# A change to a kernel

A Trainium2 kernel in raw Bass. Each change is traced through the code before it is run; then its result is given, and at the end why.

## The inputs

From the reference program:

~~~python
kernel_name = 'mk_adj_resnorm_d1_adj_r2_e5d22d'
_drawn_inputs = setup_inputs
def setup_inputs(seed: int=0):
    np.random.seed(seed)
    _w = jnp.asarray
    def _rec_inputs():
        import jax
        import jax.numpy as jnp
        _gk = jax.random.key(seed)
        x = 0.0002141 + 1 * jax.random.normal(jax.random.fold_in(_gk, 1), (128, 64, 384), jnp.float32)
        _a = jax.random.bernoulli(jax.random.fold_in(_gk, 2), 0.125, (128, 64, 64))
        _a = jnp.logical_or(_a, jnp.swapaxes(_a, -1, -2))
        _a = jnp.logical_or(_a, jnp.eye(64, dtype=bool))
        adj = _a.astype(jnp.int32)
        return (x, adj)
    x, adj = _rec_inputs()
    def _L0_gnn_setup():
        import jax, jax.numpy as jnp
        import numpy as np
        B, S, HID, DEP, DS, NTYPES = (8, 128, 384, 64, 384, 45)
        NEG = -1000000000.0
        key = jax.random.key(seed)
        ks = jax.random.split(key, 10)
        sc = lambda fan_in: 1.0 / np.sqrt(fan_in)
        return {'h': jax.random.normal(ks[0], (B, S, HID), dtype=jnp.float32), 'dep_type_matrix': jax.random.randint(ks[1], (B, S, S), 0, NTYPES), 'dep_emb_table': jax.random.normal(ks[2], (NTYPES, DEP), dtype=jnp.float32), 'W1_w': jax.random.normal(ks[3], (HID + DEP, DS), dtype=jnp.float32) * sc(HID + DEP), 'W1_b': jnp.zeros((DS,), dtype=jnp.float32), 'W2_w': jax.random.normal(ks[4], (HID + DEP, DS), dtype=jnp.float32) * sc(HID + DEP), 'W2_b': jnp.zeros((DS,), dtype=jnp.float32), 'gcn_w': jax.random.normal(ks[5], (HID, HID), dtype=jnp.float32) * sc(HID), 'gcn_b': jnp.zeros((HID,), dtype=jnp.float32), 'Wo_w': jax.random.normal(ks[6], (DS, HID), dtype=jnp.float32) * sc(DS), 'Wo_b': jnp.zeros((HID,), dtype=jnp.float32)}
    _L0_gnn_all = _L0_gnn_setup()
    _L0_gnn_in = {k: v for k, v in _L0_gnn_all.items() if k in ('dep_emb_table', 'W1_w', 'W1_b', 'W2_w', 'W2_b', 'gcn_w', 'gcn_b', 'Wo_w', 'Wo_b')}
    del _L0_gnn_all
    return {'x': x, 'adj': adj, 'L0_gnn_dep_emb_table': _L0_gnn_in['dep_emb_table'], 'L0_gnn_W1_w': _L0_gnn_in['W1_w'], 'L0_gnn_W1_b': _L0_gnn_in['W1_b'], 'L0_gnn_W2_w': _L0_gnn_in['W2_w'], 'L0_gnn_W2_b': _L0_gnn_in['W2_b'], 'L0_gnn_gcn_w': _L0_gnn_in['gcn_w'], 'L0_gnn_gcn_b': _L0_gnn_in['gcn_b'], 'L0_gnn_Wo_w': _L0_gnn_in['Wo_w'], 'L0_gnn_Wo_b': _L0_gnn_in['Wo_b']}
def setup_inputs(seed=0):
    import zlib
    import numpy as np
    out = dict(_drawn_inputs(seed))
    spreads = {'L0_gnn_W1_b': (0.0, 0.1),
     'L0_gnn_W2_b': (0.0, 0.1),
     'L0_gnn_gcn_b': (0.0, 0.1),
     'L0_gnn_Wo_b': (0.0, 0.1)}
    factors = {}
    for name, (base, spread) in spreads.items():
        noise = np.random.default_rng([zlib.crc32(name.encode()), seed]).standard_normal(out[name].shape)
        drawn = base * np.exp(spread * noise) if base else spread * noise
        out[name] = jnp.asarray(drawn.astype(out[name].dtype))
    for name, factor in factors.items():
        out[name] = (out[name] * factor).astype(out[name].dtype)
    return out
~~~

## The kernel

This version passes the check below. Parts that the changes do not touch are left out, as marked.

~~~python
from contextlib import ExitStack
import concourse.bass as bass
from concourse import mybir
F32 = mybir.dt.float32
F32R = mybir.dt.float32r
I32 = mybir.dt.int32
ALU = mybir.AluOpType
ACT = mybir.ActivationFunctionType
AX_X = mybir.AxisListType.X
AX_XY = mybir.AxisListType.XY
P = 128
SQUARE = 32
NEG = 1.0e9
EPS = 1e-5
WARM_UP = 384, 384, 192
SHARE = 256
def gnn_layernorm_kernel(nc, x, x_t, adj, adj_t, edge, biases, w1_t, w2_t, gcn_w, wo_w, wo_b, out):
    HID, TOKENS = x_t.shape
    NODES = adj.shape[2]
    EDIM, NTYPES = edge.shape[0], edge.shape[1] - 2 * HID
    C = HID // P
    PAIRS = 4
    GT = PAIRS * P
    GROUPS = TOKENS // GT
    HALVES = PAIRS // 2
    MIX = PAIRS * NODES
    LAST = GROUPS - 1
    assert 2 * NODES == P and GROUPS % 2 == 0 and GROUPS >= 4
    x_rows = x.rearrange("b n d -> (b n) d").rearrange("(g q p) d -> g p q d", q=PAIRS, p=P)
    out_rows = out.rearrange("b n d -> (b n) d").rearrange("(g q p) d -> g p q d", q=PAIRS, p=P)
    xt_cols = x_t.rearrange("(c p) (g t) -> g p c t", p=P, t=GT)
    adj_rows = adj.rearrange("(g n e) i j -> g e i n j", e=2, n=PAIRS)
    x_pair = x.rearrange("b n d -> (b n) d").rearrange("(m p) d -> m p d", p=P)
# ... lines 34 to 37 left out
    with ExitStack() as ctx:
        def sb(name, shape, dt=F32):
            return ctx.enter_context(nc.sbuf_tensor(name, shape, dt))
        def sem(name):
            return ctx.enter_context(nc.semaphore(name))
        xt_hi = sb("xt_hi", [P, 2, C, GT], F32R)
        xt_lo = sb("xt_lo", [P, 2, C, GT], F32R)
        wo_hi = sb("wo_hi", [P, C, HID], F32R)
        wo_lo = sb("wo_lo", [P, C, HID], F32R)
        z_hi = sb("z_hi", [P, C, GT], F32R)
        z_lo = sb("z_lo", [P, C, GT], F32R)
        sb("gap0", [P, 48])
        m_hi = sb("m_hi", [P, C, HID], F32R)
        m_lo = sb("m_lo", [P, C, HID], F32R)
        hs_hi = sb("hs_hi", [P, C, GT], F32R)
        hs_lo = sb("hs_lo", [P, C, GT], F32R)
        gcn_hi = sb("gcn_hi", [P, C, HID], F32R)
        gcn_lo = sb("gcn_lo", [P, C, HID], F32R)
# ... lines 56 to 72 left out
        k_sb = sb("k_sb", [P, 1])
        xt_sb = sb("xt_sb", [P, 2, C, GT])
        x_sb = sb("x_sb", [P, 2, PAIRS, HID])
        adj_sb = sb("adj_sb", [P, 2, PAIRS, NODES], I32)
        neg_sb = sb("neg_sb", [P, 2, PAIRS, NODES])
        gt_sb = sb("gt_sb", [P, C, GT])
        less_sb = sb("less_sb", [P, C, GT])
        u_row = sb("u_row", [P, HID])
        xu_row = sb("xu_row", [P, PAIRS])
# ... lines 82 to 111 left out
        u_all = sb("u_all", [P, C, NTYPES])
        r_all = sb("r_all", [P, C, NTYPES])
        k_all = sb("k_all", [P, NTYPES])
        xu_sb = sb("xu_sb", [P, NTYPES])
        xr_sb = sb("xr_sb", [P, NTYPES])
        onehot = sb("onehot", [P, NODES, NTYPES])
        pick_u = sb("pick_u", [P, NODES])
        pick_r = sb("pick_r", [P, P])
        edges = sb("edges", [P, NODES])
        u_sb = sb("u_sb", [P, C])
        u_hi = sb("u_hi", [P, HID], F32R)
        u_lo = sb("u_lo", [P, HID], F32R)
        products = onehot[:].rearrange("p m t -> p (m t)")[:, 0:PAIRS * HID].rearrange("p (q d) -> p q d", d=HID)
        banks = ctx.enter_context(nc.psum_tensor("banks", [P, 8, 512], F32))
        bank = [banks[:, i, :] for i in range(8)]
        score = bank[0]
        SCORE0_BANK = bank[0], bank[7]
        GEMM_BANK = [bank[2], bank[3], bank[1]]
        PROJ_BANK = bank[4:7]
        PROJ1_BANK = bank[1:4]
        M_BANK = bank[4:7]
        U_BANK = bank[7]
        C_BANK = bank[3]
        C_WIDTH = 32
        WARM_BANK = bank[3]
        MIX_BANK = ((4, 4, 6), (5, 5, 7))
        BLOCKS = 0, 2, 1
        K_AT = C * NODES
        edge_loaded = [sem(f"edge_loaded{i}") for i in range(2)]
        emb_ready = sem("emb_ready")
        pair_zero = sem("pair_zero")
        bias_loaded = sem("bias_loaded")
        w12_loaded = [sem(f"w12_loaded{c}") for c in range(C)]
        gcn_loaded = sem("gcn_loaded")
        wob_loaded = sem("wob_loaded")
        wo_loaded = sem("wo_loaded")
        xt0_loaded = sem("xt0_loaded")
        xt_loaded = [sem(f"xt_loaded{i}") for i in range(2)]
        x_loaded = [sem(f"x_loaded{i}") for i in range(2)]
        y_loaded = [sem(f"y_loaded{i}") for i in range(2)]
        y_last_loaded = sem("y_last_loaded")
        adj_loaded = [sem(f"adj_loaded{i}") for i in range(2)]
        stored = [sem(f"stored{i}") for i in range(2)]
        max_zero = sem("max_zero")
        adjmax = sem("adjmax")
        rowmax_ready = sem("rowmax_ready")
        rowmax_mm = sem("rowmax_mm")
        allmax_ready = sem("allmax_ready")
        general_ready = sem("general_ready")
        ident_zero = sem("ident_zero")
        ident_ready = sem("ident_ready")
        warm_zero = sem("warm_zero")
        zero_column = sem("zero_column")
        attn_zero = sem("attn_zero")
        ones_ready = sem("ones_ready")
        c_mm = sem("c_mm")
        ngb_ready = sem("ngb_ready")
        c12_sb_ready = sem("c12_sb_ready")
        c2_ready = sem("c2_ready")
        c1_ready = sem("c1_ready")
        xt0_hi = sem("xt0_hi")
        xt0_lo = sem("xt0_lo")
        m_mm = sem("m_mm")
        m_hi_ready = sem("m_hi_ready")
        m_lo_ready = sem("m_lo_ready")
        rk_mm = sem("rk_mm")
        rk_ready = sem("rk_ready")
        gcn_hi_ready = sem("gcn_hi_ready")
        gcn_lo_ready = sem("gcn_lo_ready")
        u_mm = sem("u_mm")
        u_ready = sem("u_ready")
        u_sb_ready = sem("u_sb_ready")
        u_hi_ready = sem("u_hi_ready")
        u_diag_ready = sem("u_diag_ready")
        wo_hi_ready = sem("wo_hi_ready")
        wo_lo_ready = sem("wo_lo_ready")
        xhi = sem("xhi")
        xlo = sem("xlo")
        negm = sem("negm")
        xb = sem("xb")
        proj_mm = sem("proj_mm")
        gt_ready = sem("gt_ready")
        score_mm = sem("score_mm")
        gemm_mm = sem("gemm_mm")
        mix_part = sem("mix_part")
        xu_ready = sem("xu_ready")
        srow_ready = sem("srow_ready")
        score_half = sem("score_half")
        masked_half = sem("masked_half")
        masked = sem("masked")
        expd = sem("expd")
        normed = sem("normed")
        turned = sem("turned")
        at_ready = sem("at_ready")
        mix_begun = sem("mix_begun")
        mix_mm = sem("mix_mm")
        zhi = sem("zhi")
        zlo = sem("zlo")
        hshi = sem("hshi")
        less_ready = sem("less_ready")
        hslo = sem("hslo")
        out_mm = sem("out_mm")
        added = sem("added")
        statd = sem("statd")
        aggrd = sem("aggrd")
        veps_ready = sem("veps_ready")
        rstd_ready = sem("rstd_ready")
        y_ready = sem("y_ready")
        nmr_ready = sem("nmr_ready")
        y_end = sem("y_end")
        veps_end = sem("veps_end")
        nmean_ready = sem("nmean_ready")
        centred = sem("centred")
        tail_ready = sem("tail_ready")
        kinds_ready = sem("kinds_ready")
        zero_ready = sem("zero_ready")
        c_all_mm = sem("c_all_mm")
        c_all_ready = sem("c_all_ready")
        c12_ready = sem("c12_ready")
        tables_mm = sem("tables_mm")
        tables_ready = sem("tables_ready")
        pair_xt_loaded = sem("pair_xt_loaded")
        pair_x_loaded = sem("pair_x_loaded")
# ... lines 235 to 254 left out
        def is_general(eng):
            eng.wait_ge(general_ready, 1)
            return eng.value_load(general[0:1, 0:1], min_val=0, max_val=1) > 0
        def f32(ap):
            return ap.bitcast(F32)
        def out_bank(g, q):
            if static(g, LAST - 2) and HALVES <= q:
                return bank[(3, 2)[q - HALVES]]
            if static(g, LAST - 1):
                return bank[(3, 1, 6, 7)[q]]
            if static(g, LAST):
                return bank[(3, 1, 2, 4)[q]]
            return bank[(1, 2, 3, 1)[q]]
        def gemm_bank(g):
            return [bank[2], bank[4], bank[5]] if static(g, LAST) else GEMM_BANK
        def column(g, q):
            return q + PAIRS * max(g - (LAST - 2), 0) if isinstance(g, int) else q
        def y_home(g, slot):
            if static(g, LAST):
                return xt_sb[:, 0].rearrange("p c t -> p (c t)").rearrange("p (q d) -> p q d", d=HID)
            return y_sb[:, slot]
        def hs_home(g):
            return (xt_hi[:, 0], xt_lo[:, 0]) if static(g, LAST - 1) else (hs_hi, hs_lo)
        def mixed(f):
            at, b0, b1 = MIX * (f % 2), MIX_BANK[0][f], MIX_BANK[1][f]
            halves = banks[:, b0:b1 + 1, at:at + MIX]
            return halves.rearrange("p h (q n) -> p h q n", n=NODES)
        def by_graph(row):
            return row.rearrange("p (q h n) -> p h q n", h=2, n=NODES)
        def run(eng, body):
            body(0, 0)
            body(1, 1)
            with eng.Fori(0, (GROUPS - 4) // 2) as i:
                body(2 * i + 2, 0)
                body(2 * i + 3, 1)
            body(LAST - 1, 0)
            body(LAST, 1)
        def static(g, n):
            return isinstance(g, int) and g == n
        def before(g, n):
            return not isinstance(g, int) or g < n
        def half(g, slot):
            return g // 2 if isinstance(g, int) else (g - slot) // 2
        STORES = [HALVES * (GROUPS // 2), HALVES * (GROUPS // 2 - 1) + PAIRS + 1]
        block = ctx.enter_context(nc.Block())
        @block.sync
        def _(sp):
            def load_adj(g, slot):
                for e in range(2):
                    sp.dma_start(adj_sb[e * NODES:(e + 1) * NODES, slot], adj_rows[g][e]).then_inc(adj_loaded[slot], 16)
# ... lines 305 to 308 left out
            for c in range(1, C):
                sp.dma_start(w2t_sb[:, c, 0:HID], w2_t[c * P:(c + 1) * P]).then_inc(w12_loaded[c], 16)
            sp.dma_start(xt_sb[:, 0, :, 0:GT // 2], xt_cols[0][:, :, 0:GT // 2]).then_inc(xt0_loaded, 16)
            sp.dma_start(xt_sb[:, 0, :, GT // 2:GT], xt_cols[0][:, :, GT // 2:GT]).then_inc(xt_loaded[0], 16)
            sp.dma_start(xt_sb[:, 1], xt_cols[1]).then_inc(xt_loaded[1], 16)
            sp.dma_start(x_sb[:, 0], x_rows[0]).then_inc(x_loaded[0], 16)
            load_adj(0, 0)
# ... lines 316 to 322 left out
            def body(g, par):
# ... lines 324 to 326 left out
                if before(g, GROUPS - 2):
                    sp.wait_ge(score_mm, g + 1)
                    sp.wait_ge(xlo, g + 1)
                    sp.dma_start(xt_sb[:, par], xt_cols[g + 2]).then_inc(xt_loaded[par], 16)
                    sp.wait_ge(masked, 3 * (g + 1))
                    sp.wait_ge(adjmax, g + 1)
# ... lines 333 to 361 left out
            with sp.If(again):
                sp.sem_inc(pair_stored, 1)
                with sp.Fori(0, TOKENS // P) as n:
                    sp.wait_ge(pair_stored, 1 + 16 * n)
                    sp.dma_start(xt_sb[:, 0, :, 0:P], xt_pair[n]).then_inc(pair_xt_loaded, 16)
                    sp.dma_start(x_sb[:, 0, 0, :], x_pair[n]).then_inc(pair_x_loaded, 16)
                    sp.dma_start(adj_sb[:, 0, 0, :], adj_pair[n]).then_inc(pair_adj_loaded, 16)
# ... lines 369 to 373 left out
        def _(pe):
            def three(acc, a_hi, a_lo, b_hi, b_lo, first, last):
                pe.matmul(acc, a_hi, b_hi, start=first, stop=False)
                pe.matmul(acc, a_hi, b_lo, start=False, stop=False)
                return pe.matmul(acc, a_lo, b_hi, start=False, stop=last)
            def proj(g, par, into=PROJ_BANK, parts=range(C * C)):
                for part in parts:
                    f, c = part // C, part % C
                    fs = slice(f * P, (f + 1) * P)
                    mm = three(into[f][:, 0:GT], m_hi[:, c, fs], m_lo[:, c, fs],
                               xt_hi[:, par, c, :], xt_lo[:, par, c, :], c == 0, c == C - 1)
                    if c == C - 1:
                        mm.then_inc(proj_mm, 1)
            def score_stage(g, par):
                pe.wait_ge(gt_ready, C * (g + 1))
                for n in range(PAIRS):
# ... lines 390 to 395 left out
                    for c in range(C):
                        for e in range(2):
                            ts = slice(n * P + e * NODES, n * P + (e + 1) * NODES)
                            mm = pe.matmul(into[e * NODES:(e + 1) * NODES, n * NODES:(n + 1) * NODES],
                                           gt_sb[:, c, ts], xt_sb[:, par, c, ts], start=(c == 0), stop=(c == C - 1))
                mm.then_inc(score_mm, 1)
            def gemm(g):
                for f in range(C):
# ... lines 404 to 408 left out
                    for n, c in enumerate(BLOCKS):
                        if f == 0:
                            pe.wait_ge(zlo, C * g + n + 1)
                        mm = three(gemm_bank(g)[f][:, 0:GT], gcn_hi[:, c, fs], gcn_lo[:, c, fs],
                                   z_hi[:, c, :], z_lo[:, c, :], n == 0, n == C - 1)
                    mm.then_inc(gemm_mm, 1)
# ... lines 415 to 421 left out
                def pass_of(*streams):
                    for q in range(PAIRS):
                        for f, h in streams:
                            at = MIX * (f % 2)
                            rows = slice(h * NODES, (h + 1) * NODES)
                            for e in range(2):
                                mm = pe.matmul(
                                    bank[MIX_BANK[h][f]][e * NODES:(e + 1) * NODES, at + q * NODES:at + (q + 1) * NODES],
                                    x_sb[rows, par, q, f * P + e * NODES:f * P + (e + 1) * NODES],
                                    at_sb[rows, q * NODES:(q + 1) * NODES], start=True, stop=True)
                    return mm
# ... lines 433 to 450 left out
            def warm(n):
                pe.matmul(WARM_BANK[:, 0:n], zero[:].to_broadcast([P, P]), zero[:].to_broadcast([P, n]),
                          start=True, stop=True)
# ... lines 454 to 456 left out
            def m_stage(c, blocks=range(C)):
                pe.wait_ge(w12_loaded[c], 32)
                for d in blocks:
                    mm = pe.matmul(M_BANK[d][:, 0:HID + 1], w1t_sb[:, c, d * P:(d + 1) * P], w2t_sb[:, c, :],
                                   start=(c == 0), stop=(c == C - 1))
                    if c == C - 1:
                        mm.then_inc(m_mm, 1)
            def r_stage(d):
                for c in range(C):
                    for e in range(2):
                        at = d * P + e * NODES
                        pe.matmul(score[e * NODES:(e + 1) * NODES, d * NODES:(d + 1) * NODES],
                                  w2t_sb[:, c, at:at + NODES], c1_sb[:, c:c + 1].to_broadcast([P, NODES]),
                                  start=(c == 0), stop=(c == C - 1))
# ... lines 471 to 538 left out
            with pe.If(is_general(pe)):
# ... lines 540 to 556 left out
                mm.then_inc(tables_mm, 1)
                pe.wait_ge(tables_ready, 1)
                with pe.Fori(0, TOKENS // P) as n:
                    pe.wait_ge(pair_xt_loaded, 16 * (n + 1))
                    for f in range(C):
                        for c in range(C):
                            for part in (m_hi, m_lo):
                                pe.matmul(bank[1][:, f * P:(f + 1) * P], f32(part[:, c, f * P:(f + 1) * P]),
                                          xt_sb[:, 0, c, 0:P], start=(c == 0 and part is m_hi),
                                          stop=(c == C - 1 and part is m_lo))
                    for acc, table in ((bank[2][:, 0:HID], gcn_sb), (bank[3][:, 0:NTYPES], u_all),
                                       (bank[4][:, 0:NTYPES], r_all)):
                        for c in range(C):
                            mm = pe.matmul(acc, xt_sb[:, 0, c, 0:P], table[:, c, :],
                                           start=(c == 0), stop=(c == C - 1))
                    mm.then_inc(pair_x_mm, 1)
                    pe.wait_ge(pair_x_ready, n + 1)
                    for c in range(C):
                        pe.matmul(score[:, 0:P], gt_sb[:, c, 0:P], xt_sb[:, 0, c, 0:P], start=(c == 0), stop=False)
                    pe.wait_ge(pair_pick, 6 * n + 3)
                    pe.matmul(score[:, 0:P], pick_r[:], ident[:], start=False, stop=True).then_inc(pair_score_mm, 1)
                    pe.wait_ge(pair_attn, n + 1)
                    pe.transpose(score[:, P:2 * P], attn[:, 0, :], ident[:]).then_inc(pair_turn_mm, 1)
                    pe.wait_ge(pair_at_ready, n + 1)
                    for f in range(C):
                        mm = pe.matmul(bank[5][:, f * P:(f + 1) * P], x_sb[:, 1, 0, f * P:(f + 1) * P],
                                       at_sb[:, 0:P], start=True, stop=True)
                    mm.then_inc(pair_mix_mm, 1)
                    pe.wait_ge(pair_hs_ready, n + 1)
                    for c in range(C):
                        mm = pe.matmul(bank[6][:, 0:HID], hs_sb[:, c, 0:P], wo_sb[:, c, :],
                                       start=(c == 0), stop=(c == C - 1))
                    mm.then_inc(pair_out_mm, 1)
        @block.scalar
        def _(act):
            act.dma_start(w1t_sb[:, 0], w1_t[0:P]).then_inc(w12_loaded[0], 16)
            act.dma_start(edge_sb[0:EDIM], edge[:, 0:NTYPES + HID]).then_inc(edge_loaded[0], 16)
            act.dma_start(bias_sb[:], biases).then_inc(bias_loaded, 16)
            for c in range(1, C):
                act.dma_start(w1t_sb[:, c], w1_t[c * P:(c + 1) * P]).then_inc(w12_loaded[c], 16)
            def split_x(g, slot):
                act.wait_ge(xt_loaded[slot], 16 * (half(g, slot) + 1))
                act.copy(xt_hi[:, slot], xt_sb[:, slot]).then_inc(xhi, 1)
            def project_out(g, of=PROJ_BANK, parts=range(C)):
                for f in parts:
                    act.wait_ge(proj_mm, C * g + f + 1)
                    act.activation(gt_sb[:, f, :], of[f][:, 0:GT], ACT.Identity,
                                   bias=r_sb[:, f:f + 1]).then_inc(gt_ready, 1)
            def row_terms(g):
                act.wait_ge(xu_ready, g + 1)
                act.activation(srow[:], xu_row[:], ACT.Identity, bias=k_sb[:, 0:1]).then_inc(srow_ready, 1)
            def normalise_last(g, slot, n, pairs):
                act.wait_ge(nmr_ready, n)
                for q in pairs:
                    at = column(g, q)
                    a = act.activation(y_home(g, slot)[:, q, :], y_home(g, slot)[:, q, :], ACT.Identity,
                                       bias=nmr[:, at:at + 1], scale=rstd[:, at:at + 1])
                a.then_inc(y_end, 1)
            act.wait_ge(xt0_loaded, 16)
            for c in range(C):
                act.copy(xt_hi[:, 0, c, 0:GT // 2], xt_sb[:, 0, c, 0:GT // 2]).then_inc(xt0_hi, 1)
            act.wait_ge(xt_loaded[0], 16)
            act.copy(xt_hi[:, 0, :, GT // 2:GT], xt_sb[:, 0, :, GT // 2:GT]).then_inc(xhi, 1)
            for d in range(C):
                act.wait_ge(m_mm, d + 1)
                act.copy(m_hi[:, d, :], M_BANK[d][:, 0:HID]).then_inc(m_hi_ready, 1)
            split_x(1, 1)
            act.wait_ge(gcn_loaded, 16)
            act.copy(gcn_hi[:], gcn_sb[:]).then_inc(gcn_hi_ready, 1)
            act.wait_ge(rk_ready, 2)
            project_out(0)
            row_terms(0)
            act.wait_ge(wo_loaded, 16)
            act.copy(wo_hi[:], wo_sb[:]).then_inc(wo_hi_ready, 1)
            def weigh(g):
                if static(g, 0):
                    act.wait_ge(masked_half, 3)
                else:
                    act.wait_ge(masked, 3 * (g + 1))
                for q in range(PAIRS):
                    if static(g, 0) and q == HALVES:
                        act.wait_ge(masked, 3)
                    a = act.activation(prob[:, q, :], rel[:, q, :], ACT.Exp, bias=nmax[:, q:q + 1],
                                       accum_out=psum_row[:, q:q + 1])
                a.then_inc(expd, 1)
            def split_z(g):
                act.wait_ge(mix_part, g + 1)
                for n, f in enumerate(BLOCKS):
                    if n == 1:
                        act.wait_ge(mix_mm, g + 1)
                    elif n == C - 1:
                        act.wait_ge(zlo, C * g + 1)
                    act.copy(by_graph(z_hi[:, f, :]), mixed(f)).then_inc(zhi, 1)
            def hidden(g):
                if static(g, 0):
                    act.wait_ge(ngb_ready, 1)
                else:
                    act.wait_ge(hslo, C * g)
                for f in range(C):
                    act.wait_ge(gemm_mm, C * g + f + 1)
                    act.activation(hs_home(g)[0][:, f, :], gemm_bank(g)[f][:, 0:GT], ACT.Relu,
                                   bias=gb_sb[:, f:f + 1]).then_inc(hshi, 1)
                    act.wait_ge(hshi, C * g + f + 1)
                    act.activation(less_sb[:, f, :], f32(hs_home(g)[0][:, f, :]), ACT.Identity,
                                   bias=ngb_sb[:, f:f + 1]).then_inc(less_ready, 1)
            def body(g, par):
                if static(g, 0):
                    weigh(g)
                    project_out(1, PROJ1_BANK)
                    return
                split_z(g - 1)
                if static(g, 1):
                    row_terms(g)
                    split_x(g + 1, 1 - par)
                weigh(g)
                hidden(g - 1)
                if before(g, LAST - 1):
                    split_x(g + 2, par)
                if before(g, LAST):
                    project_out(g + 1)
                    row_terms(g + 1)
                else:
                    split_z(g)
                    normalise_last(LAST - 2, 1, 1, (0, 1))
# ... lines 681 to 695 left out
            with act.If(is_general(act)):
                with act.Fori(0, TOKENS // P) as n:
# ... lines 698 to 700 left out
                    act.wait_ge(pair_turn_mm, n + 1)
                    act.copy(at_sb[:, 0:P], score[:, P:2 * P]).then_inc(pair_at_ready, 1)
                    act.wait_ge(pair_mix_mm, n + 1)
                    for f in range(C):
                        a = act.activation(hs_sb[:, f, 0:P], bank[5][:, f * P:(f + 1) * P], ACT.Relu,
                                           bias=gb_sb[:, f:f + 1])
                    a.then_inc(pair_hs_ready, 1)
        @block.vector
        def _(dve):
            def row_products(g, slot):
                dve.wait_ge(x_loaded[slot], 16 * (half(g, slot) + 1))
                if not static(g, 0):
                    dve.wait_ge(srow_ready, g)
                for q in range(PAIRS):
                    a = dve.scalar_tensor_tensor(products[:, q, :], x_sb[:, slot, q, :], 1.0, u_row[:], ALU.mult, ALU.mult,
                                                 accum_out=xu_row[:, q:q + 1])
                a.then_inc(xu_ready, 1)
            def add_x(g, slot, q):
                if q == 0:
                    dve.wait_ge(xb, g + 1)
                dve.wait_ge(out_mm, PAIRS * g + q + 1)
                dve.tensor_tensor(y_home(g, slot)[:, q, :], out_bank(g, q)[:, 0:HID], y_home(g, slot)[:, q, :],
                                  ALU.add).then_inc(added, 1)
            def statistics(g, slot, q):
                dve.wait_ge(added, PAIRS * g + q + 1)
                dve.bn_stats(stats[:, q, :], y_home(g, slot)[:, q, :]).then_inc(statd, 1)
            def residual(g, slot, q):
                add_x(g, slot, q)
                statistics(g, slot, q)
            def moments(g, pairs):
                for q in pairs:
                    a = dve.bn_aggr(mv[:, column(g, q), :], stats[:, q, :])
                a.then_inc(aggrd, 1)
            def normalise(g, slot, n, pairs):
                dve.wait_ge(rstd_ready, n)
                for q in pairs:
                    at = column(g, q)
                    a = dve.tensor_scalar(y_home(g, slot)[:, q, :], y_home(g, slot)[:, q, :], mv[:, at, 0:1], rstd[:, at:at + 1],
                                          ALU.subtract, ALU.mult)
                a.then_inc(y_ready, 1)
            dve.memset(zero[:], 0.0).then_inc(warm_zero, 1)
            dve.memset(w2t_sb[:, 0, HID:HID + 1], 0.0).then_inc(zero_column, 1)
            dve.memset(attn[:], 0.0).then_inc(attn_zero, 1)
            dve.memset(ones[:], 1.0).then_inc(ones_ready, 1)
            dve.wait_ge(ones_ready, 1)
            dve.memset(adj_max[:], 0).then_inc(max_zero, 1)
            dve.memset(edge_pair[:], 0.0).then_inc(pair_zero, 1)
            dve.wait_ge(pair_zero, 1)
            dve.wait_ge(edge_loaded[0], 16)
            dve.tensor_copy(edge_pair[0:EDIM, 0:1], emb1_sb[:, 1:2])
            dve.tensor_copy(edge_pair[EDIM:2 * EDIM, 1:2], emb1_sb[:, 1:2]).then_inc(emb_ready, 1)
            dve.tensor_copy(emb2_sb, emb1_sb)
            dve.wait_ge(bias_loaded, 16)
            dve.tensor_scalar(ngb_sb[:], gb_sb, -1.0, None, ALU.mult).then_inc(ngb_ready, 1)
            dve.wait_ge(c_mm, 1)
            dve.tensor_tensor(w2t_sb[:, 1:C, HID], C_BANK[:, 3 * C_WIDTH:2 * C * C_WIDTH:2 * C_WIDTH], b2_sb[:, 1:C],
                              ALU.add).then_inc(c2_ready, 1)
            dve.tensor_tensor(c2_sb[:], C_BANK[:, C_WIDTH:2 * C * C_WIDTH:2 * C_WIDTH], b2_sb, ALU.add).then_inc(c2_ready, 1)
            dve.tensor_tensor(c1_sb[:], C_BANK[:, 0:2 * C * C_WIDTH:2 * C_WIDTH], b1_sb, ALU.add).then_inc(c1_ready, 1)
            dve.wait_ge(c2_ready, 2)
            dve.wait_ge(c1_ready, 1)
            dve.tensor_tensor(c12_sb[:], c1_sb[:], c2_sb[:], ALU.mult).then_inc(c12_sb_ready, 1)
            for c in range(C):
                dve.wait_ge(xt0_hi, c + 1)
                dve.tensor_tensor(xt_lo[:, 0, c, 0:GT // 2], xt_sb[:, 0, c, 0:GT // 2],
                                  f32(xt_hi[:, 0, c, 0:GT // 2]), ALU.subtract).then_inc(xt0_lo, 1)
            for d in range(C):
                dve.wait_ge(m_hi_ready, d + 1)
                dve.tensor_tensor(m_lo[:, d, :], M_BANK[d][:, 0:HID], f32(m_hi[:, d, :]),
                                  ALU.subtract).then_inc(m_lo_ready, 1)
            dve.tensor_copy(u_sb[:], banks[:, 4:7, HID]).then_inc(u_sb_ready, 1)
            dve.wait_ge(ident_ready, 1)
            dve.wait_ge(u_sb_ready, 1)
            dve.tensor_copy(ones_r[:], ones[:])
            for d in range(C):
                a = dve.tensor_scalar(u_hi[:, d * P:(d + 1) * P], ident[:], u_sb[:, d:d + 1], None, ALU.mult)
            a.then_inc(u_hi_ready, 1)
            dve.wait_ge(u_hi_ready, 1)
            for d in range(C):
                a = dve.scalar_tensor_tensor(u_lo[:, d * P:(d + 1) * P], ident[:], u_sb[:, d:d + 1],
                                             f32(u_hi[:, d * P:(d + 1) * P]), ALU.mult, ALU.subtract)
            a.then_inc(u_diag_ready, 1)
            dve.wait_ge(rk_mm, 1)
            dve.tensor_copy(r_sb[:], score[:, 0:K_AT:NODES]).then_inc(rk_ready, 1)
            dve.tensor_reduce(k_sb[:], score[:, K_AT:K_AT + C], AX_X, ALU.add).then_inc(rk_ready, 1)
            dve.wait_ge(u_mm, 1)
            dve.tensor_copy(u_row[:], U_BANK[:, 0:HID]).then_inc(u_ready, 1)
            dve.wait_ge(u_ready, 1)
            row_products(0, 0)
            dve.wait_ge(gcn_hi_ready, 1)
            dve.tensor_tensor(gcn_lo[:], gcn_sb[:], f32(gcn_hi[:]), ALU.subtract).then_inc(gcn_lo_ready, 1)
            def most(slot):
                dve.tensor_tensor(adj_max[:], adj_max[:], adj_sb[:, slot], ALU.max).then_inc(adjmax, 1)
            def low_z(g):
                for n, f in enumerate(BLOCKS):
                    dve.wait_ge(zhi, C * g + n + 1)
                    for h in range(HALVES):
                        a = dve.tensor_tensor(by_graph(z_lo[:, f, :])[:, h], mixed(f)[:, h],
                                              by_graph(f32(z_hi[:, f, :]))[:, h], ALU.subtract)
                    a.then_inc(zlo, 1)
            def low_hidden(g, f):
                dve.wait_ge(less_ready, C * g + f + 1)
                dve.scalar_tensor_tensor(hs_home(g)[1][:, f, :], gemm_bank(g)[f][:, 0:GT], ngb_sb[:, f:f + 1],
                                         less_sb[:, f, :], ALU.max, ALU.subtract).then_inc(hslo, 1)
            def turn(g):
                dve.wait_ge(normed, 2 * (g + 1))
                dve.transpose(at_sb[:], weights[:].rearrange("p q n -> p (q n)")).then_inc(turned, 1)
                if static(g, LAST):
                    low_hidden(g - 1, 0)
                dve.wait_ge(turned, g + 1)
                crossed = at_sb[:].rearrange("p (q n) -> p q n", n=NODES)
                for to, of in ((1, 0), (0, 1), (3, 2), (2, 3)):
                    i, j = of % 2 * SQUARE, to % 2 * SQUARE
                    a = dve.transpose(crossed[to * SQUARE:(to + 1) * SQUARE, :, i:i + SQUARE],
                                      weights[of * SQUARE:(of + 1) * SQUARE, :, j:j + SQUARE])
                a.then_inc(at_ready, 1)
            def mask_scores(pairs, into, slot, done, count):
                qs = slice(pairs.start, pairs.stop)
                for q in pairs:
                    a = dve.scalar_tensor_tensor(rel[:, q, :], into[:, q * NODES:(q + 1) * NODES],
                                                 srow[:, q:q + 1], adj_sb[:, slot, q, :], ALU.add, ALU.mult)
                a.then_inc(done, 1)
                dve.wait_ge(done, count + 1)
                dve.tensor_tensor(rel[:, qs], rel[:, qs], neg_sb[:, slot, qs], ALU.add).then_inc(done, 1)
                dve.wait_ge(done, count + 2)
                dve.tensor_reduce(nmax[:, qs], rel[:, qs], AX_X, ALU.max, negate=True).then_inc(done, 1)
            def body(g, par):
                if not static(g, 0):
# ... lines 829 to 920 left out
                def spread(row):
                    return row.rearrange("p (o t) -> p o t", o=1).to_broadcast([P, NODES, NTYPES])
# ... lines 923 to 926 left out
                    dve.tensor_copy(x_sb[:, 1, 0, :], bank[2][:, 0:HID])
                    dve.tensor_copy(xr_sb[:], bank[4][:, 0:NTYPES])
                    dve.tensor_tensor(xu_sb[:], bank[3][:, 0:NTYPES], k_all[:], ALU.add).then_inc(pair_x_ready, 1)
                    dve.wait_ge(pair_adj_loaded, 32 * (n + 1))
                    for side, row in ((1, xr_sb), (0, xu_sb)):
                        done = 6 * n + (0 if side else 3)
                        if not side:
                            dve.wait_ge(pair_pick, done)
                        dve.tensor_tensor(onehot[:], adj_sb[:, side, 0, :].rearrange("p (m o) -> p m o", o=1)
                                          .to_broadcast([P, NODES, NTYPES]), spread(kinds[:]),
                                          ALU.is_equal).then_inc(pair_pick, 1)
                        dve.wait_ge(pair_x_ready, n + 1)
                        dve.wait_ge(pair_pick, done + 1)
                        dve.tensor_tensor(onehot[:], onehot[:], spread(row[:]), ALU.mult).then_inc(pair_pick, 1)
                        dve.wait_ge(pair_pick, done + 2)
                        if side:
                            for h in range(2):
                                ps = slice(h * NODES, (h + 1) * NODES)
                                a = dve.tensor_reduce(pick_r[ps, ps], onehot[ps], AX_X, ALU.add)
                        else:
                            a = dve.tensor_reduce(pick_u[:], onehot[:], AX_X, ALU.add)
                        a.then_inc(pair_pick, 1)
                    dve.wait_ge(pair_score_mm, n + 1)
                    dve.wait_ge(pair_pick, 6 * (n + 1))
                    for h in range(2):
                        ps = slice(h * NODES, (h + 1) * NODES)
                        a = dve.tensor_tensor(rel[ps, 0, :], score[ps, ps], pick_u[ps], ALU.add)
                    a.then_inc(pair_rel, 1)
                    dve.tensor_scalar(edges[:], adj_sb[:, 0, 0, :], 0, None, ALU.not_equal).then_inc(pair_rel, 1)
                    dve.wait_ge(pair_rel, 5 * n + 2)
                    dve.tensor_scalar(neg_sb[:, 0, 0, :], edges[:], NEG, -NEG, ALU.mult, ALU.add)
                    dve.tensor_tensor(rel[:, 0, :], rel[:, 0, :], edges[:], ALU.mult).then_inc(pair_rel, 1)
                    dve.wait_ge(pair_rel, 5 * n + 3)
                    dve.tensor_tensor(rel[:, 0, :], rel[:, 0, :], neg_sb[:, 0, 0, :], ALU.add).then_inc(pair_rel, 1)
                    dve.wait_ge(pair_rel, 5 * n + 4)
                    dve.tensor_reduce(nmax[:, 0:1], rel[:, 0, :], AX_X, ALU.max, negate=True).then_inc(pair_rel, 1)
                    dve.wait_ge(pair_exp, n + 1)
                    dve.reciprocal(rsum[:, 0:1], psum_row[:, 0:1]).then_inc(pair_rsum, 1)
                    dve.wait_ge(pair_rsum, n + 1)
                    for h in range(2):
                        ps = slice(h * NODES, (h + 1) * NODES)
                        a = dve.tensor_tensor(attn[ps, 0, ps], prob[ps, 0, :],
                                              rsum[ps, 0:1].to_broadcast([NODES, NODES]), ALU.mult)
                    a.then_inc(pair_attn, 1)
                    dve.wait_ge(pair_out_mm, n + 1)
                    dve.wait_ge(pair_x_loaded, 16 * (n + 1))
                    dve.tensor_tensor(y_sb[:, 0, 0, :], bank[6][:, 0:HID], x_sb[:, 0, 0, :],
                                      ALU.add).then_inc(pair_y, 1)
                    dve.wait_ge(pair_y, 3 * n + 1)
                    dve.tensor_tensor(y_sb[:, 0, 0, :], y_sb[:, 0, 0, :], wob_sb[:], ALU.add).then_inc(pair_y, 1)
                    dve.wait_ge(pair_y, 3 * n + 2)
                    dve.bn_stats(stats[:, 0, :], y_sb[:, 0, 0, :]).then_inc(pair_y, 1)
                    dve.wait_ge(pair_y, 3 * (n + 1))
                    dve.tensor_copy(stats[:, 1, :], stats[:, 0, :])
                    dve.bn_aggr(mv[:, 0, :], stats[:, 0, :]).then_inc(pair_aggr, 1)
                    dve.wait_ge(pair_rstd, n + 1)
                    dve.tensor_scalar(y_sb[:, 0, 0, :], y_sb[:, 0, 0, :], mv[:, 0, 0:1], rstd[:, 0:1],
                                      ALU.subtract, ALU.mult).then_inc(pair_y_ready, 1)
        @block.gpsimd
        def _(pool):
            def split_x(g, slot):
                pool.wait_ge(xhi, g + 1)
                pool.tensor_tensor(xt_lo[:, slot], xt_sb[:, slot], f32(xt_hi[:, slot]),
                                   ALU.subtract).then_inc(xlo, 1)
            def mask(g, slot):
                pool.tensor_scalar(neg_sb[:, slot], adj_sb[:, slot], NEG, -NEG, ALU.mult, ALU.add).then_inc(negm, 1)
            def bias_x(g, slot):
                if static(g, LAST):
                    pool.wait_ge(y_last_loaded, 16)
                else:
                    pool.wait_ge(y_loaded[slot], 16 * (half(g, slot) + 1))
                pool.tensor_tensor(y_home(g, slot), y_home(g, slot),
                                   wob_sb[:].rearrange("p (o n) -> p o n", o=1).to_broadcast([P, PAIRS, HID]),
                                   ALU.add).then_inc(xb, 1)
            def inverse_std(n, g, qs):
                qs = slice(column(g, qs.start), column(g, qs.start) + qs.stop - qs.start)
                pool.wait_ge(aggrd, n)
                pool.tensor_tensor(veps[:, qs], mv[:, qs, 1], eps_sb[:, qs], ALU.add).then_inc(veps_ready, 1)
                pool.wait_ge(veps_ready, n)
                pool.tensor_tensor(rstd[:, qs], veps[:, qs], mhalf[:, qs], ALU.pow).then_inc(rstd_ready, 1)
            def shift(n, g, pairs):
                pool.wait_ge(rstd_ready, n)
                for q in pairs:
                    at = column(g, q)
                    a = pool.tensor_scalar(nmr[:, at:at + 1], mv[:, at, 0:1], rstd[:, at:at + 1], -1.0, ALU.mult, ALU.mult)
                a.then_inc(nmr_ready, 1)
            pool.memset(mhalf[:], -0.5)
            pool.memset(eps_sb[:], EPS)
            pool.iota(kinds[:], pattern=[[1, NTYPES]], base=0, channel_multiplier=0).then_inc(kinds_ready, 1)
            pool.memset(ident[:], 0.0).then_inc(ident_zero, 1)
            pool.wait_ge(ident_zero, 1)
            pool.affine_select(out=ident[:], in_=ident[:], compare_op=ALU.not_equal, fill=1.0, base=0,
                               pattern=[[-1, P]], channel_multiplier=1).then_inc(ident_ready, 1)
            pool.wait_ge(xhi, 1)
            pool.tensor_tensor(xt_lo[:, 0, :, GT // 2:GT], xt_sb[:, 0, :, GT // 2:GT],
                               f32(xt_hi[:, 0, :, GT // 2:GT]), ALU.subtract).then_inc(xlo, 1)
            split_x(1, 1)
            pool.wait_ge(adj_loaded[0], 32)
            mask(0, 0)
            pool.wait_ge(wob_loaded, 16)
            def body(g, par):
                if not (static(g, 0) or static(g, 1) or static(g, LAST)):
                    inverse_std(g - 1, g - 2, slice(0, PAIRS))
                pool.wait_ge(normed, 2 * (g + 1))
                if before(g, LAST):
                    pool.wait_ge(adj_loaded[1 - par], 32 * (half(g + 1, 1 - par) + 1))
                if static(g, 1):
                    pool.wait_ge(wo_hi_ready, 1)
                    pool.tensor_tensor(wo_lo[:], wo_sb[:], f32(wo_hi[:]), ALU.subtract).then_inc(wo_lo_ready, 1)
                    pool.wait_ge(xu_ready, g + 2)
                elif not (static(g, 0) or static(g, LAST)):
                    pool.wait_ge(y_ready, HALVES * (g - 1))
                if not static(g, 0):
                    bias_x(g - 1, 1 - par)
                if static(g, LAST):
                    bias_x(g, par)
                    inverse_std(g - 1, g - 2, slice(0, PAIRS))
                    shift(g - 1, g - 2, range(PAIRS))
                    for h in range(HALVES):
                        inverse_std(g + h, g - 1, slice(2 * h, 2 * h + 2))
                        shift(g + h, g - 1, (2 * h, 2 * h + 1))
                    return
                mask(g + 1, 1 - par)
                if before(g, LAST - 1):
                    split_x(g + 2, par)
            run(pool, body)
            for q in range(PAIRS - 1):
                inverse_std(LAST + 2 + q, LAST, slice(q, q + 1))
                shift(LAST + 2 + q, LAST, (q,))
            end = slice(column(LAST, PAIRS - 1), column(LAST, PAIRS - 1) + 1)
            pool.wait_ge(veps_end, 1)
            pool.tensor_tensor(rstd[:, end], veps[:, end], mhalf[:, end], ALU.pow).then_inc(rstd_ready, 1)
            with pool.If(is_general(pool)):
                with pool.Fori(0, TOKENS // P) as n:
                    pool.wait_ge(pair_aggr, n + 1)
                    pool.tensor_tensor(veps[:, 0:1], mv[:, 0, 1:2], eps_sb[:, 0:1], ALU.add).then_inc(pair_veps, 1)
                    pool.wait_ge(pair_veps, n + 1)
                    pool.tensor_tensor(rstd[:, 0:1], veps[:, 0:1], mhalf[:, 0:1], ALU.pow).then_inc(pair_rstd, 1)
def kernel(x, adj, L0_gnn_dep_emb_table, L0_gnn_W1_w, L0_gnn_W1_b, L0_gnn_W2_w, L0_gnn_W2_b,
           L0_gnn_gcn_w, L0_gnn_gcn_b, L0_gnn_Wo_w, L0_gnn_Wo_b):
    import numpy as np
    import concourse.bacc as bacc
    from concourse.bass_utils import run_bass_kernel_spmd
    x = np.asarray(x)
    hid = x.shape[2]
    w1, w2 = np.asarray(L0_gnn_W1_w), np.asarray(L0_gnn_W2_w)
    def columns(b):
        return np.asarray(b).reshape(-1, P).T
    laid_out = {
        "x": x,
        "x_t": x.reshape(-1, hid).T,
        "adj": np.asarray(adj),
        "adj_t": np.asarray(adj).transpose(0, 2, 1),
        "edge": np.concatenate([np.asarray(L0_gnn_dep_emb_table).T, w1[hid:], w2[hid:]], axis=1),
        "biases": np.concatenate([columns(b) for b in (L0_gnn_W1_b, L0_gnn_W2_b, L0_gnn_gcn_b)], axis=1),
# ... lines 1082 to 1089 left out
    for name, a in laid_out.items():
        a = np.ascontiguousarray(a)
        arrays[f"in_{name}_dram"] = a
        args.append(nc.dram_tensor(f"in_{name}_dram", a.shape, mybir.dt.from_np(a.dtype), kind="ExternalInput").ap())
    out = nc.dram_tensor("out_0_dram", x.shape, F32, kind="ExternalOutput").ap()
# ... lines 1095 to 1098 left out
~~~

## The check

Each version is built for the chip and then run in the instruction-level simulator with its race detector on. The run must end, and the outputs must be finite and agree with the reference within bounds. A version can fail by a data race, a semaphore race, a deadlock, NaN or inf, wrong values, a read of memory that it has not written, or a refusal by the build. The simulator fills memory that was never written with NaN and refuses most reads of bytes that still belong to an earlier tile.

## Change 1, to the kernel above

~~~diff
--- before.py
+++ after.py
@@ -615,8 +615,6 @@
             act.wait_ge(xt0_loaded, 16)
             for c in range(C):
                 act.copy(xt_hi[:, 0, c, 0:GT // 2], xt_sb[:, 0, c, 0:GT // 2]).then_inc(xt0_hi, 1)
-            act.wait_ge(xt_loaded[0], 16)
-            act.copy(xt_hi[:, 0, :, GT // 2:GT], xt_sb[:, 0, :, GT // 2:GT]).then_inc(xhi, 1)
             for d in range(C):
                 act.wait_ge(m_mm, d + 1)
                 act.copy(m_hi[:, d, :], M_BANK[d][:, 0:HID]).then_inc(m_hi_ready, 1)
@@ -764,6 +762,8 @@
                 dve.wait_ge(xt0_hi, c + 1)
                 dve.tensor_tensor(xt_lo[:, 0, c, 0:GT // 2], xt_sb[:, 0, c, 0:GT // 2],
                                   f32(xt_hi[:, 0, c, 0:GT // 2]), ALU.subtract).then_inc(xt0_lo, 1)
+            dve.wait_ge(xt_loaded[0], 16)
+            dve.tensor_copy(xt_hi[:, 0, :, GT // 2:GT], xt_sb[:, 0, :, GT // 2:GT]).then_inc(xhi, 1)
             for d in range(C):
                 dve.wait_ge(m_hi_ready, d + 1)
                 dve.tensor_tensor(m_lo[:, d, :], M_BANK[d][:, 0:HID], f32(m_hi[:, d, :]),
~~~

### Trace

1. Hunk by hunk.
   - Hunk 1, scalar prologue: removes `act.wait_ge(xt_loaded[0], 16)` and the ACT copy of `xt_sb[:, 0, :, GT // 2:GT]` into `xt_hi[:, 0, :, GT // 2:GT]`, with its `.then_inc(xhi, 1)`.
   - Hunk 2, vector prologue: adds the same wait, copy (`dve.tensor_copy`) and increment after the `xt0_lo` loop and before the `m_lo` loop.

2. Shapes and legality. GT = 4 * 128 = 512, so the moved operand is [128, 3, 256], columns 256 to 511 of slot 0. Source is F32 in SBUF and destination F32R in SBUF; neither is in PSUM, and both start at partition 0. VectorE already writes F32R tiles here: `dve.tensor_copy(ones_r[:], ones[:])` and the `u_hi` write. Element counts agree. This closes as a legal instruction.

3. Source bytes. Does the new DVE read find `xt_sb` written? `sp.dma_start(xt_sb[:, 0, :, GT // 2:GT], ...).then_inc(xt_loaded[0], 16)` is the first increment of that semaphore, and the added wait asks for 16. The Trainium skill's DMA page says that only the full 16 means all data landed. That read is covered.

4. Does the removed ACT wait guard anything else on ACT? The next ACT uses of slot 0 come through `split_x(g + 2, par)` with g = 0 or later. For g = 2, slot 0, it waits `16 * (1 + 1) = 32`, which covers itself. ACT's `split_x(1, 1)` reads slot 1 under `xt_loaded[1]` at 16. Nothing else in the printed ACT lines leaned on the removed wait.

5. Can the added wait block for ever? The DVE now stops before `m_lo` until an SP load finishes. That load stands in SP's prologue with no printed wait before it (lines 305 to 308 are left out). The `m_hi` copies on ACT need `m_mm` from PE, and the M banks hold until `m_lo` reads them. No printed line makes that load wait on the DVE, so no cycle appears.

6. Now the semaphore `xhi`. Before the change every increment came from ACT, in ACT order: 1 = second half of group 0, 2 = `split_x(1, 1)`, 3 = `split_x(2, 0)`, and so on. After it, the first is on DVE and `split_x(1, 1)`, on ACT, supplies `act.copy(xt_hi[:, slot], xt_sb[:, slot]).then_inc(xhi, 1)`. The consumer in the pool prologue is:
   `pool.wait_ge(xhi, 1)`, then `pool.tensor_tensor(xt_lo[:, 0, :, GT // 2:GT], ..., f32(xt_hi[:, 0, :, GT // 2:GT]), ...)`.
   With value 1, which copy has finished is no longer determined.

7. Does anything put the DVE copy before ACT's `split_x(1, 1)`? ACT passes the `xt0_hi` copies, then three waits on `m_mm`, then `xt_loaded[1]` at 16. The printed `m_stage` increments `m_mm` after `w12_loaded` waits; its column HID comes from the DVE's `c2_ready`, which sits before the added copy and does not cover it. `m_hi_ready` runs from ACT to DVE, the wrong direction. `xt_loaded[1]` follows `xt_loaded[0]` on SP's queue, but the DMA page says completion is not FIFO per issuing engine. So a slow DVE leaves ACT free to raise `xhi` to 1 first.

8. Follow that order. Pool passes `xhi >= 1` on ACT's increment, reads `xt_hi` slot 0 columns 256 to 511 while DVE has not written them, and raises `xlo` to 1. Bytes are thus unordered too, a consequence of the ambiguous wait. In the likelier timing DVE increments first and the values are right, yet the wait remains one that two unordered increments can meet.

9. Later counts. `split_x(1, 1)` on pool waits `xhi >= 2`, which needs both increments, since ACT's third comes only in its `body(1, 1)`. That comes after `weigh(0)`, whose `masked_half` wait on DVE work lies after the added copy in DVE program order. So g = 2 and onward count as before, including the last trips. PE's own wait for `xhi` or `xlo` before `proj(0)` is in lines left out; the verdict does not need it.

10. Weighing. Legality, source bytes and deadlock closed. What stays open is `xhi`: two engines increment it with no order between them, and `pool.wait_ge(xhi, 1)` may be met by either. The ambiguity holds on every schedule; stale bytes only on some. A semaphore race is the expected first report, with the data race on `xt_hi` behind it.

Verdict before the run: it fails with a semaphore race (chance of passing: 6 in 100).

### Result

The version failed with a semaphore race.

~~~text
SemaphoreRace: Activation (I-1590) increments semaphore 156:xhi from 1 to 2 and is not ordered after Pool (I-2627)'s wait for it >= 1, which can be met by DVE (I-1941) (incremented it to 1) and also by this update: on hardware the wait may pass after either.
~~~

## Trying a fix

Steps 6 and 7 found this. In the message I-1590 is ACT's increment in `split_x(1, 1)`, I-1941 the DVE copy's, and I-2627 Pool's wait for `xhi` at 1. A repair must order ACT's increment after the DVE's; an ACT wait there also restores ACT's lost `xt_loaded[0]` cover.

~~~diff
--- before.py
+++ after.py
@@ -619,4 +619,5 @@
                 act.wait_ge(m_mm, d + 1)
                 act.copy(m_hi[:, d, :], M_BANK[d][:, 0:HID]).then_inc(m_hi_ready, 1)
+            act.wait_ge(xhi, 1)
             split_x(1, 1)
             act.wait_ge(gcn_loaded, 16)
~~~

The DVE's increment must now take `xhi` to 1 before ACT can add its own, so Pool's wait at 1 names one copy. Later `gt_ready` increments again carry the landed half of `xt_sb` to PE, and ACT's next write of slot 0 follows the DVE's. The new wait closes no printed cycle: the DVE copy needs only `xt0_hi` and the load, both earlier. Left-out waits and VectorE's F32R rounding remain small risks. Chance of passing: 91 in 100.

The patched version passed the check.

The run confirms that the patch orders the two `xhi` increments; the patched version was not run on a chip. It cures the fault and keeps the moved copy, but ACT's slot 1 split can no longer overlap that copy. The "lost" cover was not lost: `act.wait_ge(rk_ready, 2)` already put `project_out(0)` behind the DVE copy. Nor does that copy need "only" `xt0_hi` and the load; `dve.wait_ge(c_mm, 1)` precedes it. And a repair need not order ACT's increment after the DVE's: an order after Pool's wait, or a separate semaphore, would also do.

## Why change 1 failed

An increment that a wait did not count, but that can meet the wait in place of a counted one, is safe only when it is ordered after that wait or after the increments counted. Before the change one engine made both, and its strict FIFO queue gave that order.

A run on a chip could go wrong: engines run in parallel and synchronise only through semaphores, as the Trainium skill's architecture page says. How often `xt_lo` would come out wrong was not measured.

The trace in hindsight. Steps 6 and 7 decided it. Two details are false, neither touching the verdict. Step 4 has ACT's next use of slot 0 come from `split_x(g + 2, par)` at g = 0, but ACT's `body` returns early there; group 2 is split by `split_x(g + 1, 1 - par)` in `body(1, 1)`, still under a wait for 32. Step 9 says "ACT's third", but after the change that increment is the third of `xhi` and ACT's second. Its order after the DVE copy holds earlier than `weigh(0)`, through ACT's wait for `rk_ready`. Step 5 rested partly on left-out SP lines, and step 9 left PE's own wait unseen. The patched version keeps the added wait and copy in place, so the result settles that the wait does not deadlock and the F32R copy is legal. The data race of step 8 was no separate fault: once the two increments are ordered, Pool's first wait covers the DVE's bytes.

To carry over. When a copy that increments a shared counting semaphore moves to another engine, check for every wait that each increment which it does not count, but which can meet it in place of a counted one, is still ordered after the wait or after the increments it counts; if not, add one of these two orders, or give the moved copy its own semaphore and recount the waits on the old one.
